# A change to a kernel

A Trainium2 kernel in Tile for eight cores. Each change is traced through the code before it is run; then its result is given, and at the end why.

## The inputs

From the reference program:

~~~python
kernel_name = 'mk_perceiver_d1_seqx_r4_191c13'
~~~

The reference program's inputs, by name, type and shape, before any split over the cores:

~~~text
x: bfloat16 [128, 32, 1024]
ctx_1024: bfloat16 [128, 257, 256]
mask_SxS2_ff0: bfloat16 [32, 257]
L0_attn_Lambda_ri: bfloat16 [64, 2]
L0_attn_p_ri: bfloat16 [64, 2]
L0_attn_q_ri: bfloat16 [64, 2]
L0_attn_Vc_ri: bfloat16 [64, 64, 2]
L0_attn_Ct_ri: bfloat16 [1, 64, 2]
L0_attn_Bp: bfloat16 [64, 1]
L0_attn_D: bfloat16 [1]
L0_attn_log_step: bfloat16 [1]
L0_ffn_A_w: bfloat16 [512, 1024]
L0_ffn_B_w: bfloat16 [1024, 512]
L0_ffn_Wq_w: bfloat16 [16, 1024]
L0_ffn_keys: bfloat16 [64, 16]
~~~

## The kernel

This version passes the check below.

~~~python
import numpy as np
import ml_dtypes
import concourse.bass as bass
import concourse.tile as tile
from concourse import mybir
A = mybir.AluOpType
F = mybir.ActivationFunctionType
AX = mybir.AxisListType
f32 = mybir.dt.float32
bf16 = mybir.dt.bfloat16
PSUM = bass.MemoryType.PSUM
NB = 16
NT = 4
EPS = 1e-5
def input_shard_spec():
    c = ("core_a", "core_b", "hbm")
    return {"x": (c, None, None), "ctx_1024": (c, None, None)}
def _consts():
    p = np.arange(128)
    ident = np.eye(128)
    onehot = (np.arange(256)[None, :] % 32 == p[:, None] % 32).astype(float)
    col = np.arange(32)
    indk = np.zeros((128, 4, 2, 32))
    for bi in range(4):
        for h in range(2):
            indk[:, bi, h, :] = col[None, :] == (bi * 8 + h * 4 + p[:, None] // 32)
    cb = np.concatenate([ident, onehot, indk.reshape(128, 256), np.kron(np.eye(4), np.eye(32)[::-1])], axis=1)
    k = np.arange(1024)
    phi = np.pi * k / 1024
    cos2 = np.cos(phi).reshape(2, 512)
    sin2 = np.sin(phi).reshape(2, 512)
    cosn = np.repeat(cos2, 64, axis=0)
    sinn = np.repeat(sin2, 64, axis=0)
    kk = 128 * np.arange(8)[None, :] + p[:, None]
    cosc = np.cos(np.pi * kk / 1024)
    ph = 2 * np.pi * kk[:, None, :] * (np.arange(8)[None, :, None] + 0.5) / 1024
    er, ei = np.cos(ph), np.sin(ph)
    e = np.zeros((128, 2, 8, 2, 8))
    e[:, 0, :, 0, :] = er
    e[:, 0, :, 1, :] = -ei
    e[:, 1, :, 0, :] = ei
    e[:, 1, :, 1, :] = er
    ang = 2 * np.pi * np.outer(p, p) / 128
    dc = np.cos(ang) / 1024
    ds = -np.sin(ang) / 1024
    eye2 = np.zeros((128, 128))
    eye2[:64, :64] = np.eye(64)
    eye2[:64, 64:] = np.eye(64)
    cf = np.concatenate([cosn, sinn, cosc, e.reshape(128, 256), dc, ds, eye2], axis=1)
    return cb.astype(ml_dtypes.bfloat16), cf.astype(np.float32)
def kernel(tc, ins, outs):
    nc = tc.nc
    V, S, T, G = nc.vector, nc.scalar, nc.tensor, nc.gpsimd
    x, ctx, mask = ins["x"], ins["ctx_1024"], ins["mask_SxS2_ff0"]
    out = outs[0]
    cb_np, cf_np = _consts()
    cb_d = nc.inline_tensor(cb_np, name="const_b")
    cf_d = nc.inline_tensor(cf_np, name="const_f")
    from contextlib import ExitStack
    with ExitStack() as es:
        sb1 = es.enter_context(tc.tile_pool(name="sb1", bufs=1))
        sb2 = es.enter_context(tc.tile_pool(name="sb2", bufs=2))
        sb3 = es.enter_context(tc.tile_pool(name="sb3", bufs=3))
        psc = es.enter_context(tc.tile_pool(name="psc", bufs=1, space=PSUM))
        pmm = es.enter_context(tc.tile_pool(name="pmm", bufs=2, space=PSUM))
        pff = es.enter_context(tc.tile_pool(name="pff", bufs=2, space=PSUM))
        p1 = es.enter_context(tc.tile_pool(name="p1", bufs=1, space=PSUM))
        dr = es.enter_context(tc.tile_pool(name="dr", bufs=1, space=bass.MemoryType.DRAM))
        every = sb1.tile([128, 8, NT, 1024], bf16, name="every")
        xf = x[:, :, :].flatten_outer_dims()
        xt = [sb1.tile([128, 1024], bf16, name=f"x{t}") for t in range(NT)]
        cn = []
        def load_ctx(t, parts):
            c = sb1.tile([128, 4, 2, 256], bf16, name=f"ctx{t}", tag="cx", bufs=3)
            cn.append(c)
            n = 4 // parts
            for i in range(parts):
                nc.sync.dma_start(
                    out=c[:, i * n:(i + 1) * n].rearrange("p b c f -> p b (c f)"),
                    in_=ctx[t * 4 + i * n:t * 4 + (i + 1) * n, 0:256, :].rearrange("b (p c) f -> p b (c f)", c=2))
        prm_b = sb1.tile([64, 6], bf16, name="prm_b")
        lam_b = sb1.tile([64, 2], bf16, name="lam_b")
        vc_b = sb1.tile([64, 64, 2], bf16, name="vc_b")
        bp_b = sb1.tile([64, 64], bf16, name="bp_b")
        ls_b = sb1.tile([64, 1], bf16, name="ls_b")
        d_b = sb1.tile([1, 1], bf16, name="d_b")
        cb = sb1.tile([128, 768], bf16, name="cb")
        cf = sb1.tile([128, 1672], f32, name="cf")
        warm = sb1.tile([1, 1], f32, name="warm")
        V.memset(warm[:], 0.0)
        S.activation(warm[:], warm[:], F.Exp)
        nhalf = sb1.tile([128, 1], f32, name="nhalf")
        V.memset(nhalf[:], -0.5)
        nc.sync.dma_start(out=xt[0][:], in_=xf[0:128, :])
        nc.scalar.dma_start(out=cb[:], in_=cb_d[:, :])
        nc.scalar.dma_start(out=vc_b[:], in_=ins["L0_attn_Vc_ri"][:, :, :])
        load_ctx(0, 4)
        nc.scalar.dma_start(out=bp_b[:], in_=ins["L0_attn_Bp"][:, :].rearrange("n o -> o n").broadcast_to([64, 64]))
        nc.scalar.dma_start(out=prm_b[:, 0:2], in_=ins["L0_attn_Ct_ri"][0, :, :])
        nc.scalar.dma_start(out=prm_b[:, 2:4], in_=ins["L0_attn_q_ri"][:, :])
        nc.scalar.dma_start(out=prm_b[:, 4:6], in_=ins["L0_attn_p_ri"][:, :])
        nc.sync.dma_start(out=lam_b[:], in_=ins["L0_attn_Lambda_ri"][:, :])
        nc.sync.dma_start(out=ls_b[:], in_=ins["L0_attn_log_step"][:].unsqueeze(0).broadcast_to([64, 1]))
        nc.sync.dma_start(out=d_b[:], in_=ins["L0_attn_D"][:].unsqueeze(0))
        ident = cb[:, 0:128]
        onehot = cb[:, 128:384]
        flip = cb[:, 640:768]
        indk = cb[:, 384:640].rearrange("p (b h c) -> p b h c", b=4, h=2)
        mrep = sb1.tile([128, 257], bf16, name="mrep")
        nc.sync.dma_start(out=mrep[:], in_=mask[:, :].unsqueeze(0).broadcast_to([4, 32, 257]))
        ctl = sb1.tile([NB, 256], bf16, name="ctl")
        nc.sync.dma_start(out=ctl[:], in_=ctx[:, 256, :])
        v256 = sb1.tile([32, NT, 33], bf16, name="v256")
        V.memset(v256[:], 1.0)
        for t in range(NT):
            nc.sync.dma_start(
                out=v256[:, t, 0:32],
                in_=ctx[t * 4:t * 4 + 4, 256, :].rearrange("b (g d) -> b g d", d=32))
        nc.sync.dma_start(out=cf[:], in_=cf_d[:, :])
        a_n = sb1.tile([128, 4, 1024], bf16, name="a_n")
        b_n = sb1.tile([128, 8, 512], bf16, name="b_n")
        wq = sb1.tile([16, 1024], bf16, name="wq")
        ky = sb1.tile([64, 16], bf16, name="ky")
        nc.sync.dma_start(out=xt[1][:], in_=xf[128:256, :])
        load_ctx(1, 1)
        nc.sync.dma_start(out=a_n[:], in_=ins["L0_ffn_A_w"][:, :].rearrange("(j p) m -> p j m", p=128))
        nc.sync.dma_start(out=wq[:], in_=ins["L0_ffn_Wq_w"][:, :])
        nc.sync.dma_start(out=ky[:], in_=ins["L0_ffn_keys"][:, :])
        nc.sync.dma_start(out=b_n[:], in_=ins["L0_ffn_B_w"][:, :].rearrange("(j p) m -> p j m", p=128))
        for t in range(2, NT):
            nc.sync.dma_start(out=xt[t][:], in_=xf[t * 128:(t + 1) * 128, :])
            load_ctx(t, 1)
        v33 = [sb1.tile([128, 4, 2, 8, 33], bf16, name=f"v33_{t}") for t in range(2)]
        for t in range(2):
            V.memset(v33[t][:, :, :, :, 32:33], 1.0)
        ones = sb1.tile([128, 1], bf16, name="ones")
        V.memset(ones[:], 1.0)
        mz = sb1.tile([128, 32], bf16, name="mz")
        V.memset(mz[:], 0.0)
        mrows = [sb1.tile([128, 128], bf16, name=f"mrow{i}") for i in range(2)]
        for m in mrows:
            V.memset(m[:], 0.0)
        crow = sb1.tile([128, 1024], bf16, name="crow")
        V.memset(crow[:], 0.0)
        V.tensor_copy(mz[0:32, :], mrep[0:32, 256:257].broadcast_to([32, 32]))
        ptl = p1.tile([128, 2, NB], bf16, name="ptl", tag="tr")
        for h in range(2):
            T.transpose(ptl[:, h], ctl[:, h * 128:(h + 1) * 128], ident[0:NB, 0:NB])
        k256 = sb1.tile([128, 2, NB], bf16, name="k256")
        V.tensor_copy(k256[:], ptl[:])
        kd = sb1.tile([128, NT, 4, 2, 32], bf16, name="kd")
        vd = sb1.tile([32, 2, 4, 8, 33], bf16, name="vd")
        def tails(t):
            for h in range(2):
                G.tensor_tensor(
                    kd[:, t, :, h, :], indk[:, :, h, :],
                    k256[:, h, t * 4:t * 4 + 4].unsqueeze(2).broadcast_to([128, 4, 32]), A.mult)
            G.tensor_tensor(
                vd[:, t % 2].rearrange("p b g e -> p (b g) e"),
                ident[0:32, 0:32].unsqueeze(2).broadcast_to([32, 32, 33]),
                v256[:, t, :].unsqueeze(1).broadcast_to([32, 32, 33]), A.mult)
        def rstd_of(mv, name, scale=1.0):
            ve = sb3.tile([128, 2], f32, name=name, tag="rstd")
            if scale == 1.0:
                V.tensor_scalar(ve[:, 0:1], mv[:, 1:2], EPS, None, A.add)
            else:
                V.tensor_scalar(ve[:, 0:1], mv[:, 1:2], EPS, scale, A.add, A.mult)
            G.tensor_tensor(ve[:, 1:2], ve[:, 0:1], nhalf[:], A.pow)
            return ve[:, 1:2]
        def stats(src, name):
            st = sb3.tile([128, 2, 6], f32, name=name + "s", tag="bst")
            for i in range(2):
                V.bn_stats(st[:, i], src[:, i * 512:(i + 1) * 512])
            mv = sb3.tile([128, 2], f32, name=name + "m", tag="bmv")
            V.bn_aggr(mv[:], st[:])
            return mv
        xp, qT, et, kT, ex, an, x1T = {}, {}, {}, {}, {}, {}, {}
        qs = {}
        def q_stats(t):
            mv = stats(xt[t], f"q{t}")
            rs = rstd_of(mv, f"qr{t}", 32.0)
            xp[t] = sb2.tile([128, 2, 4, 4, 32], bf16, name="xp")
            for h in range(2):
                G.tensor_copy(xp[t][:, h], xt[t][:, h * 512:(h + 1) * 512].rearrange("p (g r d) -> p r g d", g=4, r=4))
            qs[t] = (mv, rs)
        def q_norm(t):
            mv, rs = qs[t]
            qn = sb2.tile([128, 1024], bf16, name="qn", bufs=1)
            V.tensor_scalar(qn[:], xp[t][:].rearrange("p h r g d -> p (h r g d)"), mv[:, 0:1], rs, A.subtract, A.mult)
            qs[t] = qn
        def q_trans(t):
            pq = p1.tile([128, 2, 4, 128], bf16, name="pq", tag="tr")
            qv = qs[t][:].rearrange("p (h r k) -> p h r k", h=2, r=4)
            for h in range(2):
                for r in range(4):
                    T.transpose(pq[:, h, r], qv[:, h, r], ident)
            qT[t] = sb2.tile([128, 2, 4, 128], bf16, name="qT")
            S.copy(qT[t][:], pq[:])
        def q_tail(t):
            pe = p1.tile([32, 128], f32, name="pe", tag="tr")
            T.matmul(pe[:], lhsT=mz[:], rhs=onehot[:, 0:128], start=True, stop=False)
            for bi in range(4):
                for h in range(2):
                    T.matmul(pe[:].rearrange("p (r s) -> p r s", r=4), lhsT=kd[:, t, bi, h, :],
                             rhs=qT[t][:, h, :, bi * 32:bi * 32 + 32], start=False, stop=(bi == 3 and h == 1))
            et[t] = sb2.tile([32, 128], bf16, name="et")
            S.activation(et[t][:], pe[:], F.Exp)
        def keys(i):
            t, bi = divmod(i, 4)
            pk = p1.tile([128, 2, 256], bf16, name="pk", tag="tr")
            for h in range(2):
                for c in range(2):
                    T.transpose(pk[:, h, c * 128:(c + 1) * 128], cn[t][:, bi, c, h * 128:(h + 1) * 128], ident)
            kT[i] = sb2.tile([128, 2, 256], bf16, name="kT")
            V.tensor_copy(kT[i][:], pk[:])
            G.tensor_copy(v33[t % 2][:, bi, :, :, 0:32], cn[t][:, bi].rearrange("p c (g d) -> p c g d", d=32))
        def scores(i, gp):
            t, bi = divmod(i, 4)
            ps = psc.tile([128, 2, 2, 2, 128], f32, name="ps")
            for c in range(2):
                for g2 in range(2):
                    lo = 32 * (2 * gp + g2)
                    T.matmul(ps[:, g2, :, c, :], lhsT=mrep[lo:lo + 32, c:256:2],
                             rhs=onehot[lo:lo + 32, :].rearrange("p (h k) -> p h k", h=2),
                             start=(c == 0), stop=False, skip_group_check=True)
            for c in range(2):
                for h in range(2):
                    for g2 in range(2):
                        lo = 32 * (2 * gp + g2)
                        T.matmul(ps[:, g2, h, c, :].rearrange("p (r s) -> p r s", r=4),
                                 lhsT=kT[i][lo:lo + 32, h, c * 128:(c + 1) * 128],
                                 rhs=qT[t][lo:lo + 32, h, :, bi * 32:bi * 32 + 32],
                                 start=False, stop=(c == 1 and h == 1), skip_group_check=True)
            e = sb3.tile([128, 2, 2, 2, 128], bf16, name="e", bufs=3)
            S.activation(e[:], ps[:], F.Exp)
            ex[i, gp] = e
        def values(i):
            t, bi = divmod(i, 4)
            pv = p1.tile([128, 8, 33], f32, name="pv", tag="pv")
            T.matmul(pv[:], lhsT=et[t][:], rhs=vd[:, t % 2, bi], start=True, stop=False, skip_group_check=True)
            for gp in range(2):
                for g2 in range(2):
                    for h in range(2):
                        g = h * 4 + gp * 2 + g2
                        for c in range(2):
                            T.matmul(pv[:, g, :], lhsT=ex[i, gp][:, g2, h, c, :], rhs=v33[t % 2][:, bi, c, g, :],
                                     start=False, stop=(gp == 1 and g2 == 1 and h == 1 and c == 1),
                                     skip_group_check=True)
            rc = sb3.tile([128, 8], f32, name="rc")
            V.reciprocal(rc[:], pv[:, :, 32])
            an[i] = sb1.tile([128, 8, 32], bf16, name=f"an{bi}", tag=f"an{bi}", bufs=2)
            V.tensor_tensor(an[i][:], pv[:, :, 0:32], rc[:].unsqueeze(2).broadcast_to([128, 8, 32]), A.mult)
        toep = sb1.tile([128, 1024], bf16, name="toep")
        def s4_gen():
            cosn, sinn = cf[:, 0:512], cf[:, 512:1024]
            cosc = cf[:, 1024:1032]
            ec = cf[:, 1032:1288].rearrange("p (o i) -> p o i", o=16)
            dc, ds = cf[:, 1288:1416], cf[:, 1416:1544]
            eye2 = cf[0:64, 1544:1672]
            w = sb1.tile([64, 128], f32, name="s4w")
            G.tensor_tensor(w[:].rearrange("p (c j) -> p c j", c=2),
                            vc_b[:].rearrange("p j c -> p c j"),
                            bp_b[:].unsqueeze(1).broadcast_to([64, 2, 64]), A.mult)
            X = sb1.tile([64, 2, 2], f32, name="s4X")
            Y = sb1.tile([64, 2, 2], f32, name="s4Y")
            V.tensor_reduce(Y[:, 0, :], w[:].rearrange("p (c j) -> p c j", c=2), AX.X, A.add)
            G.tensor_copy(X[:], prm_b[:, 0:4].rearrange("p (a c) -> p a c", a=2))
            G.tensor_copy(Y[:, 1, :], prm_b[:, 4:6])
            prm = sb1.tile([64, 20], f32, name="prm")
            t1 = sb1.tile([64, 2, 2, 2], f32, name="s4t1")
            t2 = sb1.tile([64, 2, 2, 2], f32, name="s4t2")
            for i, tt in ((0, t1), (1, t2)):
                G.tensor_tensor(tt[:].rearrange("p a b c -> p a (b c)"),
                                X[:, :, i:i + 1].broadcast_to([64, 2, 4]),
                                Y[:].rearrange("p b c -> p (b c)").unsqueeze(1).broadcast_to([64, 2, 4]), A.mult)
            vm = prm[:, 0:16].rearrange("p (m a b c) -> p m a b c", m=2, a=2, b=2)
            G.tensor_tensor(vm[:, 0, :, :, 0], t1[:, :, :, 0], t2[:, :, :, 1], A.add)
            G.tensor_tensor(vm[:, 0, :, :, 1], t1[:, :, :, 1], t2[:, :, :, 0], A.subtract)
            G.tensor_copy(vm[:, 1, :, :, 0], vm[:, 0, :, :, 1])
            G.tensor_scalar(vm[:, 1, :, :, 1], vm[:, 0, :, :, 0], -1.0, None, A.mult)
            G.tensor_scalar(prm[:, 16:17], lam_b[:, 0:1], -1.0, None, A.mult)
            G.tensor_copy(prm[:, 17:18], lam_b[:, 1:2])
            ex = sb1.tile([64, 1], f32, name="s4ex")
            S.activation(ex[:], ls_b[:], F.Exp, scale=-1.0)
            G.tensor_scalar(prm[:, 18:19], ex[:], 2.0, None, A.mult)
            yield
            pp = pmm.tile([128, 19], f32, name="pp", tag="mm")
            T.matmul(pp[:], lhsT=eye2, rhs=prm[:, 0:19], start=True, stop=True)
            pm = sb1.tile([128, 19], f32, name="pm")
            V.tensor_copy(pm[:], pp[:])
            a = sb1.tile([128, 512], f32, name="s4a")
            b = sb1.tile([128, 512], f32, name="s4b")
            c = sb1.tile([128, 512], f32, name="s4c")
            d = sb1.tile([128, 512], f32, name="s4d")
            V.tensor_scalar(a[:], cosn, pm[:, 16:17], None, A.mult)
            V.tensor_scalar(c[:], cosn, pm[:, 17:18], None, A.mult)
            V.scalar_tensor_tensor(b[:], sinn, pm[:, 18:19], c[:], A.mult, A.subtract)
            G.tensor_tensor(c[:], a[:], a[:], A.mult)
            V.tensor_tensor(d[:], b[:], b[:], A.mult)
            V.tensor_tensor(d[:], d[:], c[:], A.add)
            V.reciprocal(c[:], d[:])
            G.tensor_tensor(a[:], a[:], c[:], A.mult)
            V.tensor_tensor(b[:], b[:], c[:], A.mult)
            yield
            ts = sb1.tile([128, 8, 8], f32, name="s4ts")
            for h in range(2):
                pt = pmm.tile([128, 4, 8], f32, name="pt", tag="mm")
                lo = 64 * h
                for cc in range(4):
                    T.matmul(pt[:, cc, :], lhsT=a[lo:lo + 64, cc * 128:(cc + 1) * 128], rhs=pm[lo:lo + 64, 0:8],
                             start=(cc == 0), stop=False, skip_group_check=True)
                    T.matmul(pt[:, cc, :], lhsT=b[lo:lo + 64, cc * 128:(cc + 1) * 128], rhs=pm[lo:lo + 64, 8:16],
                             start=False, stop=(cc == 3), skip_group_check=True)
                V.tensor_copy(ts[:, h * 4:h * 4 + 4, :], pt[:])
            z = sb1.tile([128, 12, 8], f32, name="s4z")
            def tx(i, c):
                return ts[:, :, 2 * i + c]
            def m(o, p, q, op=A.mult):
                G.tensor_tensor(z[:, o], p, q, op)
            m(0, tx(3, 0), cosc)
            G.tensor_scalar(z[:, 0], z[:, 0], 1.0, None, A.add)
            m(1, tx(3, 1), cosc)
            m(2, z[:, 0], z[:, 0])
            m(3, z[:, 1], z[:, 1])
            m(2, z[:, 2], z[:, 3], A.add)
            V.reciprocal(z[:, 4], z[:, 2])
            m(4, z[:, 4], cosc)
            m(5, tx(1, 0), tx(2, 0))
            m(6, tx(1, 1), tx(2, 1))
            m(5, z[:, 5], z[:, 6], A.subtract)
            m(7, tx(1, 0), tx(2, 1))
            m(8, tx(1, 1), tx(2, 0))
            m(7, z[:, 7], z[:, 8], A.add)
            m(8, z[:, 5], z[:, 0])
            m(9, z[:, 7], z[:, 1])
            m(8, z[:, 8], z[:, 9], A.add)
            m(9, z[:, 7], z[:, 0])
            m(10, z[:, 5], z[:, 1])
            m(9, z[:, 9], z[:, 10], A.subtract)
            m(8, z[:, 8], z[:, 4])
            m(9, z[:, 9], z[:, 4])
            ar = sb1.tile([128, 2, 8], f32, name="s4ar")
            G.tensor_tensor(ar[:, 0], tx(0, 0), z[:, 8], A.subtract)
            G.tensor_tensor(ar[:, 1], tx(0, 1), z[:, 9], A.subtract)
            pb = sb1.tile([128, 16, 16], f32, name="s4pb")
            G.tensor_tensor(pb[:], ec, ar[:].rearrange("p a b -> p (a b)").unsqueeze(1).broadcast_to([128, 16, 16]),
                            A.mult)
            bs = sb1.tile([128, 16], f32, name="s4bs")
            V.tensor_reduce(bs[:], pb[:], AX.X, A.add)
            yield
            pkk = pmm.tile([128, 8], f32, name="pkk", tag="mm")
            T.matmul(pkk[:], lhsT=dc, rhs=bs[:, 0:8], start=True, stop=False)
            T.matmul(pkk[:], lhsT=ds, rhs=bs[:, 8:16], start=False, stop=True)
            ks = sb1.tile([128, 8], f32, name="ks")
            V.tensor_copy(ks[:], pkk[:])
            V.tensor_tensor(ks[0:1, 0:1], ks[0:1, 0:1], d_b[:], A.add)
            kb = sb1.tile([128, 8], bf16, name="kb")
            V.tensor_copy(kb[:], ks[:])
            kpad = dr.tile([1, 1536], bf16, name="kpad")
            zr = sb1.tile([1, 512], bf16, name="zr")
            G.memset(zr[:], 0.0)
            nc.sync.dma_start(out=kpad[:, 0:512], in_=zr[:])
            nc.sync.dma_start(out=kpad[0, 512:1536].rearrange("(p e) -> p e", e=8), in_=kb[:])
            base = kpad[:]
            hank = sb1.tile([128, 1024], bf16, name="hank", tag="s4d")
            for g in range(4):
                src = bass.AP(base.tensor, base.offset + 512 - 31 - 128 * g, [[1, 32], [1, 1024]])
                nc.sync.dma_start(out=hank[32 * g:32 * g + 32, :], in_=src)
            yield
            for h in range(2):
                ph = pmm.tile([128, 512], f32, name="ph", tag="mm")
                T.matmul(ph[:], lhsT=flip, rhs=hank[:, h * 512:(h + 1) * 512], start=True, stop=True)
                V.tensor_copy(toep[:, h * 512:(h + 1) * 512], ph[:])
            yield
            for h in range(2):
                pc = p1.tile([1, 512], f32, name="pc", tag="tr")
                conv(pc, lambda hh, r: ones[:], h)
                V.tensor_copy(crow[0:1, h * 512:(h + 1) * 512], pc[:])
        def conv(po, lhs, h, last=True, part=None):
            n = 0 if part != 1 else 1
            for hh in range(h + 1) if part is None else (part,):
                for r in range(4):
                    off = 512 * (h - hh) - 32 * r
                    if off >= 0:
                        o, w = po[:, :], toep[:, off:off + 512]
                    else:
                        o, w = po[:, -off:512], toep[:, 0:512 + off]
                    T.matmul(o, lhsT=lhs(hh, r), rhs=w, start=(n == 0), stop=(last and hh == h and r == 3),
                             skip_group_check=True)
                    n += 1
        aT = sb1.tile([128, 8, 512], bf16, name="aT")
        bT = sb1.tile([128, 4, 1024], bf16, name="bT")
        wT = sb1.tile([128, 8, 64], bf16, name="wT")
        def weights_gen():
            ac = a_n
            am = sb1.tile([128, 8], f32, name="am")
            for j in range(4):
                S.activation(aT[:, 2 * j:2 * j + 2, :].rearrange("p a b -> p (a b)"), a_n[:, j], F.Copy, scale=-1.0 / 1024, accum_out=am[:, j:j + 1])
            yield
            for j in range(4):
                V.tensor_scalar(ac[:, j], a_n[:, j], am[:, j:j + 1], None, A.add)
            yield
            for m2 in range(4):
                pw = pff.tile([128, 2, 4, 128], bf16, name="pw", tag="ff")
                for i in range(2):
                    for j in range(4):
                        T.transpose(pw[:, i, j], ac[:, j, (m2 * 2 + i) * 128:(m2 * 2 + i + 1) * 128], ident)
                S.copy(aT[:, m2 * 2:m2 * 2 + 2, :], pw[:].rearrange("p i j n -> p i (j n)"))
                yield
            for n in range(4):
                pw = pff.tile([128, 8, 128], bf16, name="pw2", tag="ff")
                for j in range(8):
                    T.transpose(pw[:, j], b_n[:, j, n * 128:(n + 1) * 128], ident)
                S.mul(bT[:, n, :], pw[:].rearrange("p j n -> p (j n)"), 2.0)
                yield
            pk = pff.tile([16, 64], bf16, name="pkey", tag="ff")
            T.transpose(pk[:], ky[:], ident[0:64, 0:64])
            kyT = sb1.tile([16, 64], bf16, name="kyT")
            V.tensor_copy(kyT[:], pk[:])
            wc = wq
            S.activation(wT[0:16].rearrange("p m e -> p (m e)"), wq[:, 0:512], F.Copy, scale=-1.0 / 1024, accum_out=am[0:16, 5:6])
            S.activation(wT[0:16].rearrange("p m e -> p (m e)"), wq[:, 512:1024], F.Copy, scale=-1.0 / 1024, accum_out=am[0:16, 6:7])
            V.tensor_tensor(am[0:16, 4:5], am[0:16, 5:6], am[0:16, 6:7], A.add)
            V.tensor_scalar(wc[:], wq[:], am[0:16, 4:5], None, A.add)
            pw = pff.tile([128, 8, 64], f32, name="pwt", tag="ff")
            for m in range(8):
                T.matmul(pw[:, m], lhsT=wc[:, m * 128:(m + 1) * 128], rhs=kyT[:], start=(m == 0), stop=(m == 7),
                         skip_group_check=True)
            V.tensor_copy(wT[:], pw[:])
        x2s, nxts = {}, {}
        def rest1(t):
            x1 = sb2.tile([128, 2, 4, 128], bf16, name="x1T")
            xv = xp[t][:].rearrange("p h r g d -> p h r (g d)")
            for h in range(2):
                px = pmm.tile([128, 4, 128], f32, name="px", tag="mm")
                for r in range(4):
                    T.matmul(px[:, r, :], lhsT=xv[:, h, r], rhs=ident, start=(r == 0), stop=False,
                             skip_group_check=True)
                for bi in range(4):
                    T.matmul(px[:, :, bi * 32:bi * 32 + 32],
                             lhsT=an[4 * t + bi][:, h * 4:h * 4 + 4, :],
                             rhs=ident.rearrange("p (r s) -> p r s", r=4), start=False, stop=(bi == 3),
                             skip_group_check=True)
                S.copy(x1[:, h], px[:])
            yield
            mrow = mrows[t % 2]
            x1s = sb2.tile([128, 1024], bf16, name="x1s", bufs=1)
            for h in range(2):
                pi = pmm.tile([128, 512], f32, name="pi", tag="mm")
                pv_ = pi[:].rearrange("p (g r d) -> p r g d", g=4, r=4)
                for r in range(4):
                    T.matmul(pv_[:, r], lhsT=x1[:, h, r, :], rhs=ident.rearrange("p (g d) -> p g d", g=4),
                             start=(r == 0), stop=(r == 3), skip_group_check=True)
                S.copy(x1s[:, h * 512:(h + 1) * 512], pi[:])
            yield
            mv = stats(x1s, f"c{t}")
            mb = sb2.tile([128, 1], bf16, name="mb")
            V.tensor_scalar(mb[:], mv[:, 0:1], -1.0, None, A.mult)
            rs = rstd_of(mv, f"cr{t}")
            po = []
            for h in range(2):
                p = pmm.tile([128, 512], f32, name="po", tag="mm")
                if h == 1:
                    conv(p, lambda hh, r: x1[:, hh, r, :], h, last=False, part=0)
                    yield
                    conv(p, lambda hh, r: x1[:, hh, r, :], h, last=False, part=1)
                    mean_row(t, mb)
                else:
                    conv(p, lambda hh, r: x1[:, hh, r, :], h, last=False)
                po.append(p)
                yield
            x2 = x2s[t] = sb2.tile([128, 1024], bf16, name="x2", bufs=3)
            for h in range(2):
                T.matmul(po[h][:], lhsT=mrow[:], rhs=crow[:, h * 512:(h + 1) * 512], start=False, stop=True,
                         skip_group_check=True)
                V.scalar_tensor_tensor(x2[:, h * 512:(h + 1) * 512], po[h][:], rs, x1s[:, h * 512:(h + 1) * 512],
                                       A.mult, A.add)
        def mean_row(t, mb):
            pm_ = p1.tile([1, 128], f32, name="pmean", tag="tr")
            T.matmul(pm_[:], lhsT=mb[:], rhs=ident, start=True, stop=True)
            V.tensor_copy(mrows[t % 2][0:1, :], pm_[:])
        def rest2(t):
            x2 = x2s[t]
            u2T = sb2.tile([128, 8, 128], bf16, name="u2T", bufs=1)
            pu = pff.tile([128, 8, 128], bf16, name="pu", tag="ff")
            for m in range(8):
                T.transpose(pu[:, m], x2[:, m * 128:(m + 1) * 128], ident)
            S.copy(u2T[:], pu[:])
            mv2 = stats(x2, f"f{t}")
            rs2 = rstd_of(mv2, f"fr{t}")
            yield
            psr = pff.tile([128, 64], f32, name="psr", tag="ff")
            for m in range(8):
                T.matmul(psr[:], lhsT=u2T[:, m], rhs=wT[:, m], start=(m == 0), stop=(m == 7))
            s0 = sb2.tile([128, 64], f32, name="s0")
            V.tensor_copy(s0[:], psr[:])
            pz = pff.tile([128, 512], f32, name="pz", tag="ff")
            for m in range(4):
                T.matmul(pz[:], lhsT=u2T[:, m], rhs=aT[:, m], start=(m == 0), stop=False)
            yield
            for m in range(4, 8):
                T.matmul(pz[:], lhsT=u2T[:, m], rhs=aT[:, m], start=False, stop=(m == 7))
            r8 = sb2.tile([128, 16], f32, name="r8")
            s1 = sb2.tile([128, 64], f32, name="s1")
            s2 = sb2.tile([128, 64], f32, name="s2")
            nm = sb2.tile([128, 4], f32, name="nm")
            V.max(r8[:, 0:8], s0[:])
            V.scalar_tensor_tensor(nm[:, 0:1], r8[:, 0:1], -1.0, rs2, A.mult, A.mult)
            eg = sb2.tile([128, 64], f32, name="eg")
            S.activation(eg[:], s0[:], F.Exp, bias=nm[:, 0:1], scale=rs2)
            V.match_replace(s1[:], r8[:, 0:8], s0[:], -3e38)
            V.max(r8[:, 8:16], s1[:])
            V.match_replace(s2[:], r8[:, 8:16], s1[:], -3e38)
            gt = sb2.tile([128, 64], f32, name="gt")
            V.scalar_tensor_tensor(gt[:], s2[:], -3e38, eg[:], A.is_le, A.mult, accum_out=nm[:, 1:2])
            V.reciprocal(nm[:, 2:3], nm[:, 1:2])
            V.tensor_tensor(nm[:, 3:4], nm[:, 2:3], rs2, A.mult)
            zg = sb2.tile([128, 64, 8], bf16, name="zg")
            V.scalar_tensor_tensor(zg[:], pz[:].rearrange("p (e k) -> p e k", k=8), nm[:, 3:4],
                                   gt[:].unsqueeze(2).broadcast_to([128, 64, 8]), A.mult, A.mult)
            yield
            zf = zg[:].rearrange("p e k -> p (e k)")
            pzt = pff.tile([128, 4, 128], bf16, name="pzt", tag="ff")
            for n in range(4):
                T.transpose(pzt[:, n], zf[:, n * 128:(n + 1) * 128], ident)
            zT = sb2.tile([128, 4, 128], bf16, name="zT")
            V.tensor_copy(zT[:], pzt[:])
            yield
            o = sb2.tile([128, 1024], bf16, name="o")
            for h in range(2):
                pf = pff.tile([128, 512], f32, name="pf", tag="ff")
                for n in range(4):
                    T.matmul(pf[:], lhsT=zT[:, n], rhs=bT[:, n, h * 512:(h + 1) * 512], start=(n == 0), stop=(n == 3))
                V.tensor_tensor(o[:, h * 512:(h + 1) * 512], pf[:], x2[:, h * 512:(h + 1) * 512], A.add)
                if t == NT - 1:
                    send(t, o, h, NT - 1 + h)
                    store()
                yield
            if t < NT - 1:
                send(t, o, slice(0, 2), t)
        of = out[:, :, :].flatten_outer_dims().rearrange("(r t p) (h f) -> t p r h f", r=8, p=128, h=2)
        late = []
        every_ = every[:].rearrange("p r t (h f) -> p r t h f", h=2)
        with tc.collective(replica_groups=[list(range(8))], shared_outs=[every[:]], sems=NT + 1) as cc, \
                tc.manual_schedule():
            def send(t, o, h, k):
                if isinstance(h, slice):
                    dst, src, pat = every[:, :, t, :], o[:], of[t].rearrange("p r h f -> p r (h f)")
                else:
                    dst, src, pat = every[:, :, t, h * 512:(h + 1) * 512], o[:, h * 512:(h + 1) * 512], of[t][:, :, h]
                inc = cc.remote_dma_broadcast_einops(dst, src, remote_sem=cc.sems[k], repeat="R p f -> S p R f")
                cc.wait_inc(cc.sems[k], inc, acquire=[dst])
                late.append((pat, dst))
            def store():
                while late:
                    pat, dst = late.pop(0)
                    nc.sync.dma_start(out=pat, in_=dst)
            def nxt(it):
                return next(it, None)
            q_stats(0)
            q_norm(0)
            s4 = s4_gen()
            wts = weights_gen()
            q_trans(0)
            keys(0)
            tails(0)
            nxt(s4)
            r1 = r2 = iter(())
            for i in range(24):
                t, bi = divmod(i, 4)
                if bi == 0:
                    for _ in r1:
                        pass
                    if t >= 2:
                        r2 = rest2(t - 2)
                if i + 1 < 16:
                    if bi == 3:
                        q_trans(t + 1)
                    keys(i + 1)
                if i == 0:
                    q_tail(0)
                if i < 16:
                    scores(i, 0)
                if i in (1, 2, 3, 4, 5):
                    nxt(s4)
                nxt(r1)
                if bi == 0:
                    nxt(r2)
                if 1 <= i <= 16:
                    values(i - 1)
                if bi == 0:
                    if 1 <= t <= 4:
                        r1 = rest1(t - 1)
                else:
                    nxt(r2)
                if i < 16:
                    scores(i, 1)
                if bi:
                    nxt(r1)
                else:
                    nxt(r2)
                if i < 8:
                    nxt(wts)
                    nxt(wts)
                if bi == 1 and t + 1 < NT:
                    q_stats(t + 1)
                    tails(t + 1)
                if bi == 2 and t + 1 < NT:
                    q_norm(t + 1)
                if bi == 3 and t + 1 < NT:
                    q_tail(t + 1)
                if bi == 3:
                    for _ in r2:
                        pass
                if bi == 2:
                    store()
~~~

## The check

Each version is built for the chip and then run in the instruction-level simulator with its race detector on. The run must end, and the outputs must be finite and agree with the reference within bounds. A version can fail by a data race, a semaphore race, a deadlock, NaN or inf, wrong values, a read of memory that it has not written, or a refusal by the build. The simulator fills memory that was never written with NaN and refuses most reads of bytes that still belong to an earlier tile. Tile gives a tile its slot at its first write; tiles of one tag take their slots in the order in which the code first writes them, while other ready work may be reordered; a deadlock over slots is found when the kernel is built.

## Change 1, to the kernel above

~~~diff
--- before.py
+++ after.py
@@ -3,6 +3,8 @@
 import concourse.bass as bass
 import concourse.tile as tile
 from concourse import mybir
+from concourse.kernels.custom_comms.operand import DstId, get_peer_info, remote_transfer
+from concourse.libnrt import PhysicalAddress
 A = mybir.AluOpType
 F = mybir.ActivationFunctionType
 AX = mybir.AxisListType
@@ -87,12 +89,15 @@
         cb = sb1.tile([128, 768], bf16, name="cb")
         cf = sb1.tile([128, 1672], f32, name="cf")
         warm = sb1.tile([1, 1], f32, name="warm")
-        V.memset(warm[:], 0.0)
-        S.activation(warm[:], warm[:], F.Exp)
-        nhalf = sb1.tile([128, 1], f32, name="nhalf")
-        V.memset(nhalf[:], -0.5)
+        epst = sb1.tile([128, 2], f32, name="epst")
+        V.memset(warm[:], 1.0)
+        V.memset(epst[:, 0:1], EPS)
+        V.memset(epst[:, 1:2], 32 * EPS)
+        S.activation(warm[:], warm[:], F.Ln)
         nc.sync.dma_start(out=xt[0][:], in_=xf[0:128, :])
         nc.scalar.dma_start(out=cb[:], in_=cb_d[:, :])
+        mrep = sb1.tile([128, 257], bf16, name="mrep")
+        nc.scalar.dma_start(out=mrep[:], in_=mask[:, :].unsqueeze(0).broadcast_to([4, 32, 257]))
         nc.scalar.dma_start(out=vc_b[:], in_=ins["L0_attn_Vc_ri"][:, :, :])
         load_ctx(0, 4)
         nc.scalar.dma_start(out=bp_b[:], in_=ins["L0_attn_Bp"][:, :].rearrange("n o -> o n").broadcast_to([64, 64]))
@@ -106,8 +111,6 @@
         onehot = cb[:, 128:384]
         flip = cb[:, 640:768]
         indk = cb[:, 384:640].rearrange("p (b h c) -> p b h c", b=4, h=2)
-        mrep = sb1.tile([128, 257], bf16, name="mrep")
-        nc.sync.dma_start(out=mrep[:], in_=mask[:, :].unsqueeze(0).broadcast_to([4, 32, 257]))
         ctl = sb1.tile([NB, 256], bf16, name="ctl")
         nc.sync.dma_start(out=ctl[:], in_=ctx[:, 256, :])
         v256 = sb1.tile([32, NT, 33], bf16, name="v256")
@@ -142,30 +145,29 @@
             V.memset(m[:], 0.0)
         crow = sb1.tile([128, 1024], bf16, name="crow")
         V.memset(crow[:], 0.0)
-        V.tensor_copy(mz[0:32, :], mrep[0:32, 256:257].broadcast_to([32, 32]))
-        ptl = p1.tile([128, 2, NB], bf16, name="ptl", tag="tr")
-        for h in range(2):
-            T.transpose(ptl[:, h], ctl[:, h * 128:(h + 1) * 128], ident[0:NB, 0:NB])
         k256 = sb1.tile([128, 2, NB], bf16, name="k256")
-        V.tensor_copy(k256[:], ptl[:])
+        def tail_keys():
+            V.tensor_copy(mz[0:32, :], mrep[0:32, 256:257].broadcast_to([32, 32]))
+            ptl = p1.tile([128, 2, NB], bf16, name="ptl", tag="tr")
+            for h in range(2):
+                T.transpose(ptl[:, h], ctl[:, h * 128:(h + 1) * 128], ident[0:NB, 0:NB])
+            V.tensor_copy(k256[:], ptl[:])
         kd = sb1.tile([128, NT, 4, 2, 32], bf16, name="kd")
         vd = sb1.tile([32, 2, 4, 8, 33], bf16, name="vd")
-        def tails(t):
+        def tails_k(t):
             for h in range(2):
                 G.tensor_tensor(
                     kd[:, t, :, h, :], indk[:, :, h, :],
                     k256[:, h, t * 4:t * 4 + 4].unsqueeze(2).broadcast_to([128, 4, 32]), A.mult)
+        def tails_v(t):
             G.tensor_tensor(
                 vd[:, t % 2].rearrange("p b g e -> p (b g) e"),
                 ident[0:32, 0:32].unsqueeze(2).broadcast_to([32, 32, 33]),
                 v256[:, t, :].unsqueeze(1).broadcast_to([32, 32, 33]), A.mult)
         def rstd_of(mv, name, scale=1.0):
             ve = sb3.tile([128, 2], f32, name=name, tag="rstd")
-            if scale == 1.0:
-                V.tensor_scalar(ve[:, 0:1], mv[:, 1:2], EPS, None, A.add)
-            else:
-                V.tensor_scalar(ve[:, 0:1], mv[:, 1:2], EPS, scale, A.add, A.mult)
-            G.tensor_tensor(ve[:, 1:2], ve[:, 0:1], nhalf[:], A.pow)
+            S.activation(ve[:, 0:1], mv[:, 1:2], F.Ln, bias=epst[:, 1:2] if scale != 1.0 else epst[:, 0:1], scale=scale)
+            S.activation(ve[:, 1:2], ve[:, 0:1], F.Exp, scale=-0.5)
             return ve[:, 1:2]
         def stats(src, name):
             st = sb3.tile([128, 2, 6], f32, name=name + "s", tag="bst")
@@ -181,7 +183,7 @@
             rs = rstd_of(mv, f"qr{t}", 32.0)
             xp[t] = sb2.tile([128, 2, 4, 4, 32], bf16, name="xp")
             for h in range(2):
-                G.tensor_copy(xp[t][:, h], xt[t][:, h * 512:(h + 1) * 512].rearrange("p (g r d) -> p r g d", g=4, r=4))
+                (V if t == 0 else G).tensor_copy(xp[t][:, h], xt[t][:, h * 512:(h + 1) * 512].rearrange("p (g r d) -> p r g d", g=4, r=4))
             qs[t] = (mv, rs)
         def q_norm(t):
             mv, rs = qs[t]
@@ -189,7 +191,7 @@
             V.tensor_scalar(qn[:], xp[t][:].rearrange("p h r g d -> p (h r g d)"), mv[:, 0:1], rs, A.subtract, A.mult)
             qs[t] = qn
         def q_trans(t):
-            pq = p1.tile([128, 2, 4, 128], bf16, name="pq", tag="tr")
+            pq = pff.tile([128, 2, 4, 128], bf16, name="pq", tag="ff")
             qv = qs[t][:].rearrange("p (h r k) -> p h r k", h=2, r=4)
             for h in range(2):
                 for r in range(4):
@@ -197,7 +199,7 @@
             qT[t] = sb2.tile([128, 2, 4, 128], bf16, name="qT")
             S.copy(qT[t][:], pq[:])
         def q_tail(t):
-            pe = p1.tile([32, 128], f32, name="pe", tag="tr")
+            pe = pff.tile([32, 128], f32, name="pe", tag="ff")
             T.matmul(pe[:], lhsT=mz[:], rhs=onehot[:, 0:128], start=True, stop=False)
             for bi in range(4):
                 for h in range(2):
@@ -212,7 +214,9 @@
                 for c in range(2):
                     T.transpose(pk[:, h, c * 128:(c + 1) * 128], cn[t][:, bi, c, h * 128:(h + 1) * 128], ident)
             kT[i] = sb2.tile([128, 2, 256], bf16, name="kT")
-            V.tensor_copy(kT[i][:], pk[:])
+            (S.copy if i < 5 else V.tensor_copy)(kT[i][:], pk[:])
+        def vals(i):
+            t, bi = divmod(i, 4)
             G.tensor_copy(v33[t % 2][:, bi, :, :, 0:32], cn[t][:, bi].rearrange("p c (g d) -> p c g d", d=32))
         def scores(i, gp):
             t, bi = divmod(i, 4)
@@ -540,31 +544,51 @@
                 send(t, o, slice(0, 2), t)
         of = out[:, :, :].flatten_outer_dims().rearrange("(r t p) (h f) -> t p r h f", r=8, p=128, h=2)
         late = []
-        every_ = every[:].rearrange("p r t (h f) -> p r t h f", h=2)
+        phys = {}
+        for k in range(128):
+            pa = PhysicalAddress.from_phys(k)
+            phys[pa.to_logical()] = pa
         with tc.collective(replica_groups=[list(range(8))], shared_outs=[every[:]], sems=NT + 1) as cc, \
                 tc.manual_schedule():
             def send(t, o, h, k):
-                if isinstance(h, slice):
-                    dst, src, pat = every[:, :, t, :], o[:], of[t].rearrange("p r h f -> p r (h f)")
-                else:
-                    dst, src, pat = every[:, :, t, h * 512:(h + 1) * 512], o[:, h * 512:(h + 1) * 512], of[t][:, :, h]
-                inc = cc.remote_dma_broadcast_einops(dst, src, remote_sem=cc.sems[k], repeat="R p f -> S p R f")
-                cc.wait_inc(cc.sems[k], inc, acquire=[dst])
-                late.append((pat, dst))
+                cols = slice(0, 1024) if isinstance(h, slice) else slice(h * 512, (h + 1) * 512)
+                pat = of[t].rearrange("p r h f -> p r (h f)")[:, :, cols]
+                if k == 0:
+                    cc.wait_entry_barrier(synchronizes=[every[:]])
+                for arm in tc.SwitchCoreId([mybir.EngineType.Pool], n=128):
+                    rank = arm.logical % 8
+                    base = arm.logical - rank
+                    if rank:
+                        peer = get_peer_info(arm.pa, phys[base])
+                        cc.remote_dma_fused([remote_transfer(
+                            dst_ids=[DstId(rid=phys[base].rid, pnc=phys[base].pnc)],
+                            dma_engine_mask=peer.peer_dma_mask, remote_sem=cc.sems[k].sem,
+                            src=o[:, cols], dst=every[:, rank, t, cols])])
+                    else:
+                        inc = sum(get_peer_info(phys[base + q], arm.pa).peer_dma_mask.bit_count() for q in range(1, 8))
+                        cc.wait_inc(cc.sems[k], inc, acquire=[every[:, :, t, cols]])
+                late.append((pat[:, 0], o[:, cols]))
+                late.append((pat[:, 1:8], every[:, 1:8, t, cols]))
             def store():
                 while late:
-                    pat, dst = late.pop(0)
-                    nc.sync.dma_start(out=pat, in_=dst)
+                    pat, src = late.pop(0)
+                    nc.sync.dma_start(out=pat, in_=src)
             def nxt(it):
                 return next(it, None)
+            s4 = s4_gen()
+            wts = weights_gen()
             q_stats(0)
             q_norm(0)
-            s4 = s4_gen()
-            wts = weights_gen()
+            keys(0)
             q_trans(0)
-            keys(0)
-            tails(0)
             nxt(s4)
+            vals(0)
+            tail_keys()
+            tails_k(0)
+            keys(1)
+            vals(1)
+            nxt(s4)
+            tails_v(0)
             r1 = r2 = iter(())
             for i in range(24):
                 t, bi = divmod(i, 4)
@@ -573,15 +597,16 @@
                         pass
                     if t >= 2:
                         r2 = rest2(t - 2)
-                if i + 1 < 16:
+                if 1 < i + 1 < 16:
                     if bi == 3:
                         q_trans(t + 1)
                     keys(i + 1)
+                    vals(i + 1)
+                if i < 16:
+                    scores(i, 0)
                 if i == 0:
                     q_tail(0)
-                if i < 16:
-                    scores(i, 0)
-                if i in (1, 2, 3, 4, 5):
+                if i in (2, 3, 4):
                     nxt(s4)
                 nxt(r1)
                 if bi == 0:
@@ -595,17 +620,20 @@
                     nxt(r2)
                 if i < 16:
                     scores(i, 1)
+                if i == 5:
+                    nxt(s4)
                 if bi:
                     nxt(r1)
                 else:
                     nxt(r2)
-                if i < 8:
+                if 1 < i < 8:
                     nxt(wts)
                     nxt(wts)
                 if bi == 1 and t + 1 < NT:
                     q_stats(t + 1)
-                    tails(t + 1)
+                    tails_k(t + 1)
                 if bi == 2 and t + 1 < NT:
+                    tails_v(t + 1)
                     q_norm(t + 1)
                 if bi == 3 and t + 1 < NT:
                     q_tail(t + 1)
~~~

### Trace

1. The hunks in the diff's order.
   - Imports: peer information, `remote_transfer`, `PhysicalAddress`.
   - `nhalf` goes, `epst` [128,2] comes, and the warm-up uses `F.Ln`. The `mrep` load moves to the scalar queue.
   - The `mz` copy, `ptl` and `k256` move into `tail_keys()`. `tails` splits into `tails_k` and `tails_v`.
   - `rstd_of` becomes two ScalarE activations.
   - `xp[0]` is copied by VectorE. `pq` and `pe` move from tag "tr" to tag "ff". `kT` for i<5 is copied by ScalarE. `vals` leaves `keys`.
   - `send` becomes seven point-to-point transfers to rank 0 of each group of eight. `store` reads `o` for block 0 and `every[:, 1:8]` for the rest.
   - The prologue and loop call order changes for s4, wts, q_tail and tails.

2. `rstd_of`: the old result was ((var+EPS)*scale)^-0.5. The new one is exp(-0.5*ln(scale*var+bias)), with bias 32*EPS when scale is 32 and EPS otherwise. These are equal. `epst` is written by two memsets over all 128 partitions before use, and a [128,1] fp32 bias is a legal pointer operand. The Trainium skill's ScalarE page puts exp and ln together in one table set, and its fitting error is tiny beside bf16. `nhalf` has no reader left.

3. Moved names. `mrep` is now created before `tail_keys` and `scores`, its only readers. `mz` is zeroed, then rows 0:32 are filled in `tail_keys()`. `q_tail(0)` reads it at i=0, which is later. `k256` is written in `tail_keys()` before `tails_k(0)`. `kd[:, t+1]` is made at bi=1 and read by `q_tail(t+1)` at bi=3.

4. Could `tails_v(t+1)` overwrite a `vd` half in use? At t=1, bi=2 (i=6) it writes half 0 for t=2. The last reader of half 0 is `values(3)`, called at i=4. For the first trip, `tails_v(0)` precedes `values(0)` at i=1. Both uses are separated in program order and tracked.

5. `vals(i)` runs for 0 and 1 in the prologue and for i+1 from 2 to 15 in the loop, so all sixteen are covered. The guard `1 < i + 1 < 16` skips only key 1, already made. `q_trans(t+1)` needs bi=3, so it is not skipped at i=0.
   The "cx" tag has three slots, so ctx3 waits for ctx0, whose last readers are `keys(3)` and `vals(3)` at i=2. The kpad DMAs, on the same sync queue, come at i=3. GpSimd reaches `vals(3)` without needing kpad, so no cycle forms.

6. PSUM: `ps` takes 2*2*2*128*4 = 4096 bytes, two banks. "mm" has two, "ff" two, "tr" and "pv" one each: eight. `pq` is 2*4*128*2 = 2048 bytes, and `pe` is 512; each fits a bank.
   Can "ff" with two slots lock? At i=8, `rest2(0)` makes `pu` (freed by ScalarE), `psr` (freed by `s0`) and `pz`, held over a yield. The second half of `pz` and its VectorE reader come at i=9, before `pzt` at i=10 and `pq` at i=11. In the prologue `pq` is copied before `pe`. Each reader sits ahead of the next claim but one, so no cycle exists. `ptl` in "tr" follows `pk` of key 0, which ScalarE has emptied.

7. s4 has six segments. The prologue runs two, then i=2 runs the `z` segment, i=3 kpad/hank, i=4 `toep`, and i=5 `crow`. `rest1(0)` starts at i=5 and its first `conv` is at i=6, after `toep`; `crow` is read later still. At i=5 the `pc` tile takes "tr" after `keys(6)`, whose copy is already queued. All six segments run.

8. wts has eleven segments. `1 < i < 8` gives i=2..7, twelve calls: the last segment, `wT`, falls at i=7. `rest2(0)` reads `wT` and `aT` from i=8. One call is spare.

9. `send`, shapes: for t=0, `o[:, 0:1024]` is [128,1024] and `every[:, rank, 0, 0:1024]` is the same. `pat[:, 1:8]` is [128,7,1024], matching `every[:, 1:8, t, cols]`. Indices k run 0,1,2,3,4 with five semaphores, each used once, so no two rounds can share a wait.
   The receiver's `inc` sums `get_peer_info(phys[base + q], arm.pa)` masks over q=1..7, the same ordered pair as the sender's `get_peer_info(arm.pa, phys[base])`. The count per engine lies in unprinted helper code.

10. Entry: `wait_entry_barrier(synchronizes=[every[:]])` comes at k=0, before any transfer. Later rounds write other t or other columns, so no slot of `every` is written twice. On rank 0, Pool blocks in `wait_inc` until seven peers have sent. The peers wait on rank 0 only at the barrier, which precedes, so the wait ends. `acquire=[every[:, :, t, cols]]` orders the store's read on rank 0.

11. `o` has two slots. `o` of t=0 is stored by `store()` at i=14, and `o` of t=2 is first written about i=18. Whether the fused transfer holds its source until read depends on unprinted helper code.

12. Ranks 1 to 7: `if rank:` sends only, yet `late.append((pat[:, 1:8], every[:, 1:8, t, cols]))` runs on every core. There `every[:, 1:8]` has no arriving data, so those cores' `out` blocks 1..7 hold fill, and block 0 holds their own result. Is that a fault? It is if the check compares every core's copy or faults such a DMA read. It is not if the replicated result is taken from the first core of each group. No printed line says which copy is compared. Rank 0's copy is complete: own `o` plus seven acquired blocks.

13. Weighing: arithmetic, order, slots, banks and counts close. The riskiest new access is the store of `every[:, 1:8]`. On rank 0 it is closed by `cc.wait_inc(cc.sems[k], inc, acquire=[every[:, :, t, cols]])`; on the other ranks the copy is deliberately meaningless. Should those copies count, NaN or an unwritten read would come first. The gather is consistently built around rank 0, so the forecast leans narrowly to a pass.

Verdict before the run: it passes the check (chance of passing: 57 in 100).

### Result

The version read memory that it had not written, or went out of bounds.

~~~text
concourse.bass_interp.WorkerFailure: Worker process crashed during simulation: 2 (exit code 1), 3 (exit code 1), 4 (exit code 1), 5 (exit code 1), 6 (exit code 1), 7 (exit code 1)
Worker 2 raised RuntimeError: Attempt to read data for sbuf tensor every_117 (id: 6) accessed memory that's uninitialized
(The other workers' errors are in this exception's `raised`, and on stderr.)
~~~

## Trying a fix

Step 12 found it: worker 2 reads `every_117`, the source of `late.append((pat[:, 1:8], every[:, 1:8, t, cols]))`, where no peer sends; workers 2 to 7 are listed. Blocks 1 to 7 need defined contents on ranks that receive nothing, before the entry barrier.

~~~diff
--- before.py
+++ after.py
@@ -146,4 +146,5 @@
         crow = sb1.tile([128, 1024], bf16, name="crow")
         V.memset(crow[:], 0.0)
+        G.memset(every[:, 1:8].rearrange("p r t f -> p (r t f)"), 0.0)
         k256 = sb1.tile([128, 2, NB], bf16, name="k256")
         def tail_keys():
~~~

Every byte of `every[:, 1:8]` is now written locally before it can be stored. On rank 0 the transfers replace the zeros, provided that the ready signal follows the memset through `shared_outs`. No space is added. Ranks 1 to 7 store zeros in blocks 1 to 7, so a comparison of every core's output would report wrong values. That comparison and the mask counts are the main risks. Chance of passing: 62 in 100.

The patched version passed the check.

The pass confirms that `every[:, 1:8]` is written before the stores read it, and that zeros stored there on ranks 1 to 7 are not compared with the full result; the patched version was not run on a chip. The patch mostly quiets the check: both stores still run everywhere and rank 0's result is unchanged. "before the entry barrier" matters only on rank 0, where peers overwrite the zeros.

## Why change 1 failed

For a DMA store out of SBUF, as here, the check fails "a read of memory that it has not written", on any core and whether or not the value is used. Before the change, `remote_dma_broadcast_einops` filled every block of `every` on every core, so an unconditional `store()` was safe. A declared count orders a core's later accesses to a buffer; it supplies no data. On a chip the DMA would likely copy whatever bytes lay there into an output nobody needs (not run), so likely only the checker objects.

The trace in hindsight. Step 12 found the exact read and named a faulted DMA read as one possibility, but then made the verdict hang on which core's output is compared. That was the wrong question: the simulator runs each core, so the read fails before any comparison. Step 13 called the copy "deliberately meaningless" and leaned to a pass; the printed rule and the unconditional `late.append` had already decided it. The pass of the patched version shows that the comparison itself was no obstacle.

Step 10 is also wrong in saying Pool "blocks in `wait_inc`". With no `block_collective=True` the call executes nothing; it makes later accesses to `every[:, :, t, cols]` on that core wait. Step 11 puts the first write of `o` for t=2 at about i=18; counting the yields of `rest2(2)` puts it at i=19, still after the store at i=14.

To carry over. When a symmetric broadcast becomes a gather to one core, check on each rank that every read of the landing buffer has a writer there. A store left outside the rank branch reads unwritten memory on every rank where nothing has written its source, even if its output is never compared.
